# A change to a kernel

A Trainium2 kernel in raw Bass. Each change is traced through the code before it is run; then its result is given, and at the end why.

## The inputs

From the reference program:

~~~python
kernel_name = 'mk_xattn_ffn_d4_seqx_r8_65de11'
~~~

The reference program's inputs, by name, type and shape:

~~~text
x: float32 [2, 256, 512]
ctx_4096: float32 [2, 512, 512]
mask_1x1xSxS2_ff0: float32 [1, 1, 256, 512]
L0_xattn_x1_scale: float32 [1]
L0_xattn_x1_zp: float32 [1]
L0_xattn_x2_scale: float32 [1]
L0_xattn_x2_zp: float32 [1]
L0_ffn_qweight: int32 [8, 512, 16]
L0_ffn_lut4: float32 [512, 16]
L0_ffn_lut8: float32 [512, 256]
L0_ffn_bias: float32 [512]
L1_xattn_Wq_d: float32 [512, 64]
L1_xattn_W_qk: float32 [64, 512]
L1_xattn_Wkv_d: float32 [512, 32]
L1_xattn_Wv_u: float32 [32, 512]
L1_ffn_w_gate: float32 [1376, 512]
L1_ffn_w_up: float32 [1376, 512]
L1_ffn_w_down: float32 [512, 1376]
L1_ffn_s_gate: float32 [1]
L1_ffn_s_up: float32 [1]
L1_ffn_s_down: float32 [1]
L2_xattn_q_proj_w: float32 [4096, 512]
L2_xattn_k_proj_w: float32 [1024, 512]
L2_xattn_v_proj_w: float32 [1024, 512]
L2_xattn_o_proj_w: float32 [512, 4096]
L2_xattn_q_norm_w: float32 [128]
L2_xattn_k_norm_w: float32 [128]
L2_ffn_router_weight: float32 [64, 512]
L2_ffn_router_bias: float32 [64]
L2_ffn_expert_bias: float32 [64, 512]
L3_xattn_conv_w: float32 [1, 2, 7]
L3_xattn_bn_gamma: float32 [1]
L3_xattn_bn_beta: float32 [1]
L3_ffn_Wb: float32 [512, 512]
L3_ffn_bias: float32 [512]
L3_ffn_Wr: float32 [8, 512]
L3_ffn_A: float32 [8, 16, 512]
L3_ffn_Bm: float32 [8, 512, 16]
~~~

## The kernel

This version passes the check below. Parts that the changes do not touch are left out, as marked.

~~~python
from contextlib import ExitStack
import numpy as np
import concourse.bass as bass
from concourse import mybir
F32, BF16, I32, U16, F32R = mybir.dt.float32, mybir.dt.bfloat16, mybir.dt.int32, mybir.dt.uint16, mybir.dt.float32r
ALU = mybir.AluOpType
ACT = mybir.ActivationFunctionType
AX = mybir.AxisListType
P = 128
B, SEQ, D = 2, 256, 512
CTX = 512
TILES = B * SEQ // P
TPB = SEQ // P
KT = D // P
CTILES = B * CTX // P
# ... lines 16 to 19 left out
class Own:
    def __init__(self, engine, semaphore):
        self.engine, self.semaphore, self.count = engine, semaphore, 0
    def __call__(self, instruction):
        instruction.then_inc(self.semaphore, 1)
        self.count += 1
    def wait(self):
        self.engine.wait_ge(self.semaphore, self.count)
class Core:
    def __init__(self, nc, stack):
        self.nc, self.stack, self.norms, self.turned, self.label = nc, stack, 0, 0, ""
        self.used, self.stale = [], []
        sb = self.sbuf
        self.x = sb("x", [P, TILES, D], F32)
        self.xn = sb("xn", [P, TILES, D], F32)
        self.xnT = sb("xnT", [P, KT, TILES * P], F32)
        self.ctxT = sb("ctxT", [P, KT, B * CTX], F32)
        self.ident = sb("ident", [P, P], F32)
        self.ident16 = sb("ident16", [P, P], BF16)
        self.ones = sb("ones", [P, P], F32)
        self.minus_half = sb("minus_half", [P, 8], F32)
        self.stats = sb("stats", [P, TILES, 6], F32)
        self.meanvar = sb("meanvar", [P, TILES, 2], F32)
        self.varep = sb("varep", [P, TILES], F32)
        self.rstd = sb("rstd", [P, TILES], F32)
        bisection_buffers(self)
        self.bank = [stack.enter_context(nc.psum_tensor(f"bank{i}", [P, 512], F32)) for i in range(BANKS)]
        self.vown = Own(nc.vector, self.keep("vector_own"))
        self.pown = Own(nc.gpsimd, self.keep("gpsimd_own"))
        self.aown = Own(nc.scalar, self.keep("scalar_own"))
        self.variance_ready = self.keep("variance_ready")
        self.rstd_ready = self.keep("rstd_ready")
        self.xn_ready = self.keep("xn_ready")
        self.xnT_in_psum = self.keep("xnT_in_psum")
        self.down_psum = self.keep("down_psum")
        self.last_updated = self.keep("last_updated")
        self.down_scale = self.sbuf("down_scale", [P, TILES], F32)
        self.xnT_ready = self.keep("xnT_ready")
        self.x_loaded = self.keep("x_loaded")
        self.tile_variance = self.keep("tile_variance")
        self.tile_rstd = self.keep("tile_rstd")
        self.tile_xn = self.keep("tile_xn")
        self.tile_norms = 0
        self.ctxT_loaded = self.keep("ctxT_loaded")
    def sbuf(self, name, shape, dtype, stack=None, side="left"):
        return (stack or self.stack).enter_context(self.nc.sbuf_tensor(self.label + name, shape, dtype, side=side))
# ... lines 66 to 68 left out
    def begin(self, layer):
        self.label = layer.__name__ + "_"
# ... lines 71 to 74 left out
    def keep(self, name):
        return self.stack.enter_context(self.nc.semaphore(name))
def at(step, per, c):
    i, offset = step
    return per * offset + c if i is None else i * (2 * per) + (per * offset + c)
def after(step, steps=1):
    return step[0], step[1] + steps
def is_start(step):
    return step[0] is None and step[1] == 0
class LoopOwn:
    def __init__(self, engine, semaphore, i, per, base):
        self.engine, self.semaphore, self.i, self.per, self.base, self.count = engine, semaphore, i, per, base, 0
    def __call__(self, instruction):
        instruction.then_inc(self.semaphore, 1)
        self.count += 1
# ... lines 90 to 95 stand in the diff
    def __call__(self, instruction):
        instruction.then_inc(self.semaphore, 1)
        self.count += 1
    def wait(self):
        self.engine.wait_ge(self.semaphore, at(self.step, self.per, self.count))
# ... lines 101 to 103 left out
def norm_statistics(k):
    v = k.nc.vector
    for t in range(TILES):
        k.vown(v.bn_stats(k.stats[:, t, :], k.x[:, t, :]))
    k.vown.wait()
    for t in range(TILES):
        k.vown(v.bn_aggr(k.meanvar[:, t, :], k.stats[:, t, :]))
    k.vown.wait()
    v.tensor_scalar(k.varep[:, :], k.meanvar[:, :, 1], EPS, None, ALU.add).then_inc(k.variance_ready, 1)
def norm_rows(k, n, halves=None):
    v = k.nc.vector
    v.wait_ge(k.rstd_ready, n + 1)
    for t in range(TILES):
        to, source = k.xn[:, t, :], k.x[:, t, :]
        if halves is not None:
# ... lines 119 to 140 left out
def tile_norms_vector(k, n, ready=None):
    v, own = k.nc.vector, k.vown
    done = {}
    def stats(t):
        if ready is not None:
# ... lines 146 to 148 left out
    def aggregate(t):
        v.wait_ge(own.semaphore, done["s", t])
        own(v.bn_aggr(k.meanvar[:, t, :], k.stats[:, t, :]))
        done["a", t] = own.count
    def variance(t):
        v.wait_ge(own.semaphore, done["a", t])
        v.tensor_scalar(k.varep[:, t:t + 1], k.meanvar[:, t, 1:2], EPS, None, ALU.add).then_inc(k.tile_variance, 1)
    def rows(t):
# ... lines 157 to 176 left out
    v, own = k.nc.vector, k.vown
# ... lines 178 to 199 left out
class TernaryWeights:
    PIECES = [(GATE, f, P, INNER) for f in range(KT)] + [(UP, f, P, INNER) for f in range(KT)] + \
# ... lines 202 to 204 left out
    def __init__(self, k, stack, dram, scratch):
        sb = lambda name, shape, dtype: k.sbuf("tw_" + name, shape, dtype, stack)
        small = lambda name, shape, dtype: k.sbuf("tw_" + name, shape, dtype)
        self.dram, self.scratch = dram, scratch
        self.total = small("total", [P, len(self.PIECES)], F32)
        self.sums = small("sums", [P, 3], F32)
        self.bound = small("bound", [P, 2, 3], F32)
        self.winv = small("winv", [P, 3], F32)
        self.wscale = small("wscale", [P, 3], F32)
        self.scales = small("scales", [P, 3], F32)
        self.raw = sb("raw", [P, 2, PIECE], F32)
        self.rounded = sb("rounded", [P, 2, PIECE], BF16)
        names = ("scales_loaded", "zeroed", "summed", "total_psum", "totals_taken", "bounds_ready", "rounded_ready")
        self.scales_loaded, self.zeroed, self.summed, self.total_psum, self.totals_taken, self.bounds_ready, \
            self.rounded_ready = (k.keep("tw_" + x) for x in names)
        self.loaded = [k.keep(f"tw_loaded{p}") for p in range(2)]
        self.stored = [k.keep(f"tw_stored{p}") for p in range(2)]
# ... lines 222 to 225 left out
def ternary_load(k, i, loads_before):
    tw, sp = k.ternary, k.nc.sync
    w, f, rows, width = tw.PIECES[i]
# ... lines 229 to 245 left out
def ternary_sums_scalar(k, i):
    tw, a = k.ternary, k.nc.scalar
    _, _, rows, width = tw.PIECES[i]
# ... lines 249 to 252 left out
    a.activation(raw, raw, ACT.Abs, accum_out=tw.total[0:rows, i:i + 1]).then_inc(tw.summed, 1)
def ternary_sums_vector(k, i):
    tw, v = k.ternary, k.nc.vector
    _, _, rows, width = tw.PIECES[i]
# ... lines 257 to 264 left out
def ternary_bounds_vector(k, bank):
# ... lines 266 to 269 left out
        last = k.vown(v.tensor_reduce(tw.sums[:, w:w + 1], bank[:, tw.FIRST_OF[w]:tw.FIRST_OF[w + 1]], AX.X, ALU.add))
    k.vown.wait()
    v.engine_nop().then_inc(tw.totals_taken, 1)
    k.vown(v.tensor_scalar(tw.sums[:, :], tw.sums[:, :], 1.0 / (INNER * D), None, ALU.mult))
    k.vown.wait()
    k.vown(v.tensor_scalar(tw.bound[:, 0, :], tw.sums[:, :], EPS, None, ALU.add))
    k.vown(v.tensor_tensor(tw.wscale[:, :], tw.sums[:, :], tw.scales[:, :], ALU.mult))
    k.vown.wait()
    k.vown(v.reciprocal(tw.winv[:, :], tw.bound[:, 0, :]))
    k.vown(v.tensor_scalar(tw.bound[:, 1, :], tw.bound[:, 0, :], -1.0, None, ALU.mult))
    k.vown.wait()
# ... lines 281 to 284 left out
    for i, (w, f, rows, width) in enumerate(tw.PIECES):
# ... lines 286 to 296 left out
def ternary_round_sync(k):
    tw, sp = k.ternary, k.nc.sync
    count = len(tw.PIECES)
    def store(i):
        w, f, rows, width = tw.PIECES[i]
# ... lines 302 to 306 left out
        sp.dma_start(ternary_of(tw.scratch[w], w, f, rows, width, 3 * P), source).then_inc(tw.stored[n % 2], 16)
    sp.wait_ge(tw.summed, count)
# ... lines 309 to 317 left out
def layer0(k, dram):
# ... lines 319 to 323 left out
    PLANES, BITS = 4, 32
# ... lines 325 to 328 left out
    CODES = 2 ** PLANES
    OT = D // P
    with ExitStack() as s:
# ... lines 332 to 360 left out
        S_ = {x: k.sem(f"l0_{x}") for x in names}
# ... lines 362 to 364 left out
        with nc.Block(no_gpsimd_drain=True) as block:
            @block.sync
            def _(sp):
# ... lines 368 to 375 left out
                sp.dma_start(k.ctxT[:, :, :], dram["ctxT"].rearrange("(f p) r -> p f r", p=P)).then_inc(k.ctxT_loaded, 16)
# ... lines 377 to 379 left out
            def _(g):
# ... lines 381 to 414 left out
            def _(v):
# ... lines 416 to 419 left out
                def choose(o):
                    v.wait_ge(S_["leaves_ready"], o + 1)
                    if o in BY_POOL:
                        v.wait_ge(S_["leaves_pool"], list(BY_POOL).index(o) + 1)
                    left = tree[:, o % BUFFERS, :, :]
                    for level in range(1, PLANES):
                        step = 2 ** (level - 1)
                        count = CODES // 2 // (2 * step)
# ... lines 428 to 495 left out
            def _(a):
# ... lines 497 to 569 left out
            def _(pe):
# ... lines 571 to 668 left out
class ContextParts:
    def __init__(self, k, stack):
        self.parts = k.sbuf("context_parts", [P, 2, KT, B * CTX], F32R, stack, side="right")
        self.high, self.low = k.keep("context_high"), k.keep("context_low")
def context_split(k):
    c, g = k.context, k.nc.gpsimd
    for f in range(KT):
        g.tensor_copy(c.parts[:, 0, f, :], k.ctxT[:, f, :]).then_inc(c.high, 1)
        g.wait_ge(c.high, f + 1)
        g.tensor_tensor(c.parts[:, 1, f, :], k.ctxT[:, f, :], c.parts[:, 0, f, :], ALU.subtract).then_inc(c.low, 1)
class LatentWeights:
    def __init__(self, k, stack):
        sb = lambda name, shape, dtype: k.sbuf("l1_" + name, shape, dtype, stack)
        self.wq = sb("wq", [P, KT, 2 * LQ], F32)
        self.wkv = sb("wkv", [P, KT, P], F32)
        self.raw_v = sb("raw_v", [P, D], F32)
        self.raw_qk = sb("raw_qk", [P, HEADS1 * P], F32)
        self.wqk = sb("wqk", [P, 2, HEADS1 * P], F32R)
        self.wv = sb("wv", [P, D], F32R)
        self.keysT = sb("keysT", [P, B, CTX], F32R)
        self.qk_loaded, self.ctx_loaded, self.wq_loaded, self.wqk_high, self.wqk_low, self.wv_high, self.keys_psum, \
            self.keys_high = (k.keep("l1w_" + x) for x in ("qk_loaded", "ctx_loaded", "wq_loaded", "wqk_high", "wqk_low",
                                                           "wv_high", "keys_psum", "keys_high"))
# ... lines 692 to 703 left out
def layer1_attention(k, dram):
# ... lines 705 to 708 left out
    HEADS, HD = HEADS1, D // HEADS1
    SCALE = LKV ** -0.5
    QUADS = HEADS // 4
    UNITS = TILES * HEADS
# ... lines 713 to 718 left out
    with ExitStack() as s:
# ... lines 720 to 730 left out
        k.flags = k.xn[:, 3, :].bitcast(BF16).rearrange("p (j c) -> p j c", j=2)
# ... lines 732 to 735 left out
        S_ = {x: k.sem(f"l1a_{x}") for x in names}
        S, T, O, Q, X = k.bank[0:3], k.bank[3:5], k.bank[5], k.bank[6], k.bank[7]
        first = k.bank[0:2]
# ... lines 739 to 747 left out
        with nc.Block(no_gpsimd_drain=True) as block:
            @block.sync
            def _(sp):
# ... lines 751 to 753 left out
            def _(g):
# ... lines 755 to 760 left out
            def _(pe):
# ... lines 762 to 830 left out
                for b in range(B):
                    pe.wait_ge(k.xnT_ready, TILES * m + TPB * (b + 1))
                    rows = slice(b * SEQ, (b + 1) * SEQ)
# ... lines 834 to 865 left out
            def _(v):
# ... lines 867 to 920 left out
                counts = 0
# ... lines 922 to 965 left out
            def _(a):
# ... lines 967 to 971 left out
                def exponentials(u):
# ... lines 973 to 975 left out
                    a.activation(probs[:, u % 4, :], S[u % 3][:, :], ACT.Exp, bias=negmax[:, tile(u), head(u):head(u) + 1],
                                 accum_out=sums[:, tile(u), head(u):head(u) + 1]).then_inc(S_["probs_ready"], 1)
# ... lines 978 to 1012 left out
def layer1_ffn(k, dram):
# ... lines 1014 to 1020 left out
    with ExitStack() as s:
# ... lines 1022 to 1046 left out
        half = lambda h: slice(h * TPB, (h + 1) * TPB)
        G, U, T, O = k.bank[0:2], k.bank[2:4], k.bank[4:6], k.bank[6:8]
        with nc.Block(no_gpsimd_drain=True) as block:
            @block.sync
            def _(sp):
# ... lines 1052 to 1061 left out
            def _(g):
# ... lines 1063 to 1068 left out
            def _(a):
# ... lines 1070 to 1073 left out
                for t in range(TILES):
                    a.wait_ge(k.tile_xn, TILES * n + t + 1)
                    a.activation(t1[:, t, :], k.xn[:, t, :], ACT.Abs, accum_out=beta[:, t:t + 1]).then_inc(beta_ready, 1)
                x4T_copy(0)
                x4T_copy(1)
                def x8T_copy(t):
                    for half, (first, last) in enumerate(((0, 8), (8, IT))):
                        a.wait_ge(x8T_psum, 2 * t + half + 1)
                        rows = P if half == 0 else TAIL
# ... lines 1083 to 1108 left out
            def _(v):
# ... lines 1110 to 1190 left out
            def _(pe):
# ... lines 1192 to 1201 left out
                def turn8(t):
                    pe.wait_ge(x8_ready, t + 1)
                    for f in range(IT):
                        rows = P if f < IT - 1 else TAIL
                        half = f // 8
                        if f % 8 == 0 and t >= 1:
                            pe.wait_ge(x8T_ready, 2 * (t - 1) + half + 1)
# ... lines 1209 to 1226 left out
                def down(t):
# ... lines 1228 to 1231 left out
                    for f in range(IT):
                        rows = P if f < IT - 1 else TAIL
# ... lines 1234 to 1261 left out
class GroupWeights:
    def __init__(self, k, stack, dram):
        sb = lambda name, shape, dtype: k.sbuf("l2_" + name, shape, dtype, stack)
        self.sp = k.nc.sync
        self.ctxT2 = k.context.parts
        self.wq = sb("wq2", [P, 2, KT, GW2], F32R)
        self.wkv = sb("wkv2", [P, 2, KT, 2 * HD2], F32R)
        self.raw_kv = sb("raw_kv", [P, KT, 2 * HD2], F32)
        self.raw_q = sb("raw_qo", [P, KT, GW2], F32)
        self.wq_dram = dram["wqT"].rearrange("(f p) (g c) -> g p f c", p=P, c=GW2)
        self.wkv_dram = dram["wkvT"].rearrange("(f p) (g c) -> g p f c", p=P, c=2 * HD2)
        self.kv_loaded, self.q_loaded, self.kv_high, self.q_high, self.kv_low, self.q_low = (k.keep("l2w_" + x) for x in (
            "kv_loaded", "q_loaded", "kv_high", "q_high", "kv_low", "q_low"))
# ... lines 1275 to 1284 left out
        last = g.tensor_tensor(gw.wkv[:, 1, f:f + 2], gw.raw_kv[:, f:f + 2, :], gw.wkv[:, 0, f:f + 2], ALU.subtract)
# ... lines 1286 to 1290 left out
        last = g.tensor_tensor(gw.wq[:, 1, f], gw.raw_q[:, f, :], gw.wq[:, 0, f], ALU.subtract)
# ... lines 1292 to 1300 left out
def layer2_attention(k, dram):
    nc, n, gw = k.nc, k.tile_norms - 1, k.group_weights
    HEADS, GROUPS, HD, REP, GW = 32, GROUPS2, HD2, REP2, GW2
    STEPS = GROUPS * B
    UNITS = REP * TPB
    PAIRS = REP
    CHUNKS = 1 + TPB
    KV = CPB // 2
    COPIES = KV + TPB
# ... lines 1310 to 1320 stand in the diff
        wo = k.sbuf("wo2", [P, 2, REP, D], F32R, s)
        raw_o = gw.raw_q
        rows = k.xn
        k.flags = k.xn[:, 3, :].bitcast(BF16).rearrange("p (j c) -> p j c", j=2)
        masked = k.xnT[:, 0:2, :]
# ... lines 1326 to 1332 left out
        values = k.sbuf("values2", [P, 2, CTILES, HD], F32R, s)
# ... lines 1334 to 1337 left out
        probsT = k.sbuf("probsT2", [P, 2, 2, CPB, SEQ], F32R, s)
        statistics = k.stats[:, :, :].rearrange("p t s -> p (t s)")
        negmax, sums, inverse = (statistics[:, j * UNITS:(j + 1) * UNITS] for j in range(3))
        names = ("mask_loaded", "o_loaded", "o_high", "o_low", "xnT_psum", "xnT_high", "xnT_low",
                 "keyscale_ready", "stepped", "kv_psum", "q_psum", "rows_copied",
# ... lines 1343 to 1349 stand in the diff
        batch = lambda step: step[1] % B
        def group(step):
            i, offset = step
            return offset // 2 if i is None else i + offset // 2
        def kv_bank(step, j):
            return (S if is_start(step) else J)[j]
        def chunk_rows(step, c):
            return probs[:, 2, :] if is_start(step) and c == KEYS else rows[:, c, :]
        def added(step, c):
            return at(after(step), TPB, c)
        def headed(step, c):
            return at(after(step), 2, c)
        def turned(step, c):
            b, source = batch(step), R[:, :]
            if c == KEYS:
# ... lines 1365 to 1370 stand in the diff
                def load_o(group):
                    sp.dma_start(raw_o[:, :, :], wo_dram[group]).then_inc(S_["o_loaded"], 16)
                def spread_inverse(step):
                    sp.wait_ge(S_["inverse_ready"], at(step, 1, 1))
                    sp.dma_start(k.inverse_dram[:, :], inverse).then_inc(S_["inverse_stored"], 16)
                    sp.wait_ge(S_["inverse_stored"], at(step, 16, 16))
                    sp.dma_start(spread, k.inverse_dram.rearrange("q u -> (q u)").unsqueeze(0)
                                 .broadcast_to([P, P * UNITS])).then_inc(S_["spread_loaded"], 16)
                def run(step, last=False):
                    if step[1] % 2 == 1:
                        if not last:
                            sp.wait_ge(gw.kv_low, group(step) + 2)
                            gw.load_kv(group(step) + 2)
                        sp.wait_ge(gw.q_low, group(step) + 2)
                        load_o(group(step))
                        if not last:
                            sp.wait_ge(S_["o_low"], 2 * group(step) + 2)
                            gw.load_q(group(step) + 2)
                    spread_inverse(step)
# ... lines 1390 to 1397 left out
                run((None, 0))
                with sp.Fori(0, STEPS // 2 - 1) as i:
                    run((i, 1))
                    run((i, 2))
                run((None, STEPS - 1), last=True)
# ... lines 1403 to 1406 left out
            def _(g):
# ... lines 1408 to 1414 left out
                def o_weights_low(step, half):
                    heads = slice(half * REP // 2, (half + 1) * REP // 2)
                    if half == 0:
# ... lines 1418 to 1420 left out
                def norm(step, own, c):
                    g.wait_ge(S_["rows_copied"], at(step, COPIES, KV if c == KEYS else KV + c + 1))
                    g.sem_inc(S_["stepped"], 1)
# ... lines 1424 to 1430 left out
                def scale_heads(step, j):
                    heads = slice(2 * j, 2 * j + 2)
# ... lines 1433 to 1436 left out
                    factors = spread.rearrange("p (q u) -> p u q", u=UNITS)[:, 2 * TPB * j:2 * TPB * (j + 1), :]
                    g.tensor_tensor(now, now, factors, ALU.mult).then_inc(S_["mix_scaled"], 1)
                    g.wait_ge(S_["out_added"], added(after(step, -1), TPB))
                    g.wait_ge(S_["mix_scaled"], at(step, 2, j + 1))
                    g.sem_inc(S_["stepped"], 1)
                    g.tensor_copy(headsT[:, 0, heads, :], mixed[:, heads, :]).then_inc(S_["heads_high"], 1)
# ... lines 1443 to 1459 stand in the diff
                        return
# ... lines 1461 to 1467 stand in the diff
                g.sem_inc(S_["heads_low"], 2)
                own = StepOwn(g, S_["gpsimd_steps"], start, 2 * CHUNKS)
                tile_norm_gpsimd(k, n, 2)
# ... lines 1471 to 1481 stand in the diff
            @block.tensor
            def _(pe):
                def product(out, stationary, moving, half=None):
                    count = len(stationary)
                    tiles = range(count) if half is None else range(count)[half * count // 2:(half + 1) * count // 2]
                    for f in tiles:
                        for x, (a, b) in enumerate(PARTS):
                            last = pe.matmul(out, stationary[f][a], moving[f][b], start=f == 0 and x == 0,
                                             stop=f == count - 1 and x == 2)
                    return last
                def project_kv(step, j, h):
                    if j == 0 and h == 0:
                        pe.wait_ge(gw.kv_low, group(step) + 1)
                    if h == 0 and step[0] is None and step[1] == 1:
                        pe.wait_ge(S_["rows_copied"], KV + j + 1)
                    elif h == 0:
                        pe.wait_ge(S_["rows_copied"], at(after(step, -1), COPIES, KV + j + 1))
                        pe.wait_ge(S_["out_added"], added(after(step, -3), j + 1))
# ... lines 1500 to 1505 left out
                def project_q(step, t, half):
                    if half == 0 and t == 0:
                        pe.wait_ge(gw.q_low, group(step) + 1)
                    if half == 0 and not is_start(step):
                        pe.wait_ge(S_["values_low"], at(step, KV, t + 1))
                    token = (batch(step) * TPB + t) * P
                    if half == 0 and is_start(step):
                        pe.wait_ge(k.last_updated, t + 1)
                        pe.wait_ge(S_["xnT_low"], t + 1)
                    last = product(J[t][:, :],
                                   [[xnT2[:, a, f, token:token + P] for a in range(2)] for f in range(KT)],
                                   [[wq[:, b, f, :] for b in range(2)] for f in range(KT)], half)
                    if half == 1:
                        last.then_inc(S_["q_psum"], 1)
                def project_out(step, t, half, drained=None):
                    if t == 0:
                        pe.wait_ge(S_["o_low"], 2 * group(step) + half + 1)
                        pe.wait_ge(S_["heads_low"], headed(step, half + 1))
                    if half == 0 and drained is not None:
                        pe.wait_ge(S_["rows_copied"], at(drained, COPIES, KV + t + 1))
                    elif half == 0:
                        pe.wait_ge(S_["out_added"], added(after(step, -1), t + 1))
                    token = t * P
                    last = product(J[t][:, :],
                                   [[headsT[:, a, h, token:token + P] for a in range(2)] for h in range(REP)],
                                   [[wo[:, x, h, :] for x in range(2)] for h in range(REP)], half)
                    if half == 1:
                        last.then_inc(S_["out_psum"], 1)
# ... lines 1534 to 1541 left out
                def scores(step, u):
                    h, q = u // TPB, u % TPB
                    if not is_start(step) or u >= 2:
                        pe.wait_ge(S_["max_ready"], at(step, UNITS, u - 1))
# ... lines 1546 to 1553 left out
                def turn_probs(step, u):
                    if not is_start(step) or u >= 2:
                        pe.wait_ge(S_["probsT_low"], at(step, UNITS, u - 1))
                    pe.wait_ge(S_["exp_ready"], at(step, UNITS, u + 1))
# ... lines 1558 to 1561 left out
                def mix(step, p):
                    if not is_start(step) or p >= 1:
                        pe.wait_ge(S_["mix_copied"], at(step, PAIRS, p))
                    pe.wait_ge(S_["probsT_low"], at(step, UNITS, 2 * p + 2))
# ... lines 1566 to 1569 left out
                def fill(step, u, first, last):
                    following, before = after(step), after(step, -1)
# ... lines 1572 to 1586 left out
                    if not first:
                        drained = None if last else following
                        if u == 5:
                            project_out(before, 0, 0, drained)
                        if u == 6:
                            project_out(before, 0, 1, drained)
                        if u == 7:
                            project_out(before, 1, 0, drained)
                            project_out(before, 1, 1, drained)
                def run(step, first=False, last=False):
                    following, before = after(step), after(step, -1)
                    for u in range(UNITS):
                        fill(step, u, first, last)
                        turn_probs(step, u)
                        if u + 2 < UNITS:
                            scores(step, u + 2)
                        elif not last:
                            scores(following, u + 2 - UNITS)
                        if u == 0 and not first:
                            mix(before, PAIRS - 1)
                        if u == 2:
                            mix(step, 0)
                        if u == 5:
                            mix(step, 1)
                        if u == 6:
                            mix(step, 2)
                        if not last and u in (4, 5, 6):
                            turn_rows(following, TURNS[u - 4])
                start, final = (None, 0), (None, STEPS - 1)
# ... lines 1616 to 1622 left out
                pe.sem_inc(S_["kv_psum"], 1)
# ... lines 1624 to 1649 left out
            def _(a):
                def sum_squares(c, h, source):
                    return a.activation(squares[:, h, :], source, ACT.Square,
                                        accum_out=ssq[:, c, h:h + 1])
# ... lines 1654 to 1675 left out
                def rowsT_high(step, c):
                    a.wait_ge(S_["rowsT_psum"], at(step, CHUNKS, TURNS.index(c) + 1))
# ... lines 1678 to 1682 left out
                def exponentials(step, u):
                    a.wait_ge(S_["max_ready"], at(step, UNITS, u + 1))
                    if u >= 3:
                        a.wait_ge(S_["probsT_psum"], at(step, UNITS, u - 2))
                    elif not is_start(step):
                        a.wait_ge(S_["probsT_psum"], at(step, UNITS, min(u - 1, 0)))
                    a.activation(probs[:, u % 3, :], masked[:, u % 2, :], ACT.Exp, bias=negmax[:, u:u + 1],
                                 scale=-1.0, accum_out=sums[:, u:u + 1]).then_inc(S_["exp_ready"], 1)
                def probsT_high(step, u):
                    p = u // 2
                    a.wait_ge(S_["probsT_psum"], at(step, UNITS, u + 1))
# ... lines 1694 to 1697 left out
                def copy_mixed(step, p):
                    a.wait_ge(S_["mix_psum"], at(step, PAIRS, p + 1))
                    a.wait_ge(S_["heads_low"], headed(after(step, -1), p // 2 + 1))
# ... lines 1701 to 1714 left out
                def run(step, first=False, last=False):
                    following, before = after(step), after(step, -1)
                    odd = step[1] % 2 == 1
                    for u in range(UNITS):
                        if u == 1 and not first:
                            copy_mixed(before, PAIRS - 1)
                        if not last:
                            if u in (2, 3):
                                copy_kv(following, u - 2)
                            if u == 4:
                                copy_q(following, 0)
                            if u in (5, 6, 7):
                                rowsT_high(following, TURNS[u - 5])
                            if u == 5:
                                copy_q(following, 1)
                        if u in (3, 6, 7):
                            copy_mixed(step, (3, 6, 7).index(u))
                        if u + 1 < UNITS:
                            exponentials(step, u + 1)
                        elif not last:
                            exponentials(following, 0)
                        probsT_high(step, u)
                        if odd and u == 1:
                            o_weights_high(step)
                        if not odd and u == 4:
                            kv_weights_high(group(step) + 1)
                        if not odd and u in (5, 6):
                            q_weights_high(group(step) + 1, u - 5)
                start, final = (None, 0), (None, STEPS - 1)
# ... lines 1744 to 1760 left out
                run(start, first=True)
                with a.Fori(0, STEPS // 2 - 1) as i:
                    run((i, 1))
                    run((i, 2))
                run(final, last=True)
                copy_mixed(final, PAIRS - 1)
            @block.vector
            def _(v):
# ... lines 1769 to 1773 left out
                def rowsT_low(step, c):
                    v.wait_ge(S_["rowsT_high"], at(step, CHUNKS, TURNS.index(c) + 1))
# ... lines 1776 to 1781 left out
                def maximum(step, u):
                    v.wait_ge(S_["scores_psum"], at(step, UNITS, u + 1))
                    if not is_start(step) or u >= 2:
                        v.wait_ge(S_["exp_ready"], at(step, UNITS, u - 1))
                    v.sem_inc(S_["stepped"], 1)
                    v.tensor_tensor_reduce(masked[:, u % 2, :], S[u % 2][:, :], mask[:, u % TPB, :], -1.0, 3.4e38,
                                           ALU.add, ALU.min, negmax[:, u:u + 1]).then_inc(S_["max_ready"], 1)
                def invert(step):
                    v.wait_ge(S_["exp_ready"], at(step, UNITS, UNITS))
                    v.wait_ge(S_["heads_low"], headed(after(step, -1), 2))
                    v.reciprocal(inverse, sums).then_inc(S_["inverse_ready"], 1)
                def probsT_low(step, u):
                    p = u // 2
                    v.wait_ge(S_["probsT_high"], at(step, UNITS, u + 1))
                    columns = slice(u % 2 * P, (u % 2 + 1) * P)
                    v.tensor_tensor(probsT[:, 1, p % 2, :, columns], T[u % 2][:, :].rearrange("p (c q) -> p c q", c=CPB),
                                    probsT[:, 0, p % 2, :, columns], ALU.subtract).then_inc(S_["probsT_low"], 1)
                def add_out(step, t):
                    v.wait_ge(S_["out_psum"], at(step, TPB, t + 1))
                    tile = batch(step) * TPB + t
# ... lines 1802 to 1816 stand in the diff
                            rowsT_low(following, TURNS[u - 5])
                        if u + 1 < UNITS:
                            maximum(step, u + 1)
                        elif not last:
                            maximum(following, 0)
                        if not last:
                            if u in (2, 3):
                                values_low(following, u - 2)
                            if u == 5:
# ... lines 1826 to 1842 stand in the diff
                    v.tensor_tensor(xnT2[:, 1, :, t * P:(t + 1) * P], T[t % 2][:, :].rearrange("p (f c) -> p f c", f=KT),
                                    xnT2[:, 0, :, t * P:(t + 1) * P], ALU.subtract).then_inc(S_["xnT_low"], 1)
                def last_update(t):
                    v.wait_ge(k.down_psum, t + 1)
                    v.scalar_tensor_tensor(k.x[:, t, :], J[t - TPB][:, :], k.down_scale[:, t:t + 1], k.x[:, t, :],
# ... lines 1848 to 1851 left out
                turned_low(0)
                last_update(3)
                turned_low(1)
                tile_rows_vector(k, n, 2)
                tile_variance_vector(k, 3)
# ... lines 1857 to 1891 stand in the diff
    k.found = k.sbuf("found", [P, CTILES], I32)
# ... lines 1893 to 1898 stand in the diff
def row_tile(ctxT, r):
    return ctxT[:, r // B, r % B * CTX:(r % B + 1) * CTX]
def bisection_start_count(k, own, j):
    own.wait()
    for r in (2 * j, 2 * j + 1):
        own(k.nc.vector.tensor_scalar(k.flags[:, r % 2], row_tile(k.ctxT, r), 0.0, 0.0, ALU.is_ge, ALU.add,
                                      accum_out=k.counts[:, r:r + 1]))
def bisection_start_update(k, own):
    v = k.nc.vector
    bit, mask = k.bits[:, 0, :], k.bits[:, 1, :]
    own(v.memset(k.set_bit[:, :], -1))
    own(v.memset(bit, 2 ** 30))
    own.wait()
    own(v.tensor_scalar(k.flip[:, :], k.counts[:, :], float(TOPK), None, ALU.is_lt))
    own(v.tensor_scalar(k.candidate[:, :], k.set_bit[:, :], 1, None, ALU.logical_shift_right))
    own.wait()
    own(v.tensor_scalar(mask, k.flip[:, :], -1.0, None, ALU.mult))
    own.wait()
    own(v.tensor_scalar(k.found[:, :], mask, 31, None, ALU.logical_shift_left))
    own(v.tensor_tensor(mask, mask, k.candidate[:, :], ALU.bitwise_xor))
# ... lines 1919 to 1921 left out
    own(v.tensor_tensor(k.candidate[:, :], k.found[:, :], mask, ALU.bitwise_or))
FRONT_COUNTS = 2
def first_flags(k):
    return k.xnT[:, 0, :].bitcast(BF16).rearrange("p (j c) -> p j c", j=2)
def bisection_count(k, own, j, flags=None):
    own.wait()
# ... lines 1928 to 1941 stand in the diff
    own.wait()
    if piece == 0:
        for j in two:
            own(v.tensor_scalar(k.flags[:, j], row[j], limit[:, r + j:r + j + 1], 0.0, ALU.is_gt, ALU.add,
                                accum_out=k.above[:, r + j:r + j + 1]))
    if piece == 1:
        for j in two:
            own(v.tensor_scalar(row[j][:, SEQ:2 * SEQ], row[j][:, 0:SEQ], limit[:, r + j:r + j + 1], None, ALU.is_equal))
        own(v.tensor_scalar(k.left[:, r:r + 2], k.above[:, r:r + 2], -1.0, float(TOPK), ALU.mult, ALU.add))
    if piece == 2:
        for j in two:
            own(v.tensor_tensor_scan(row[j][:, 0:SEQ], row[j][:, SEQ:2 * SEQ], row[j][:, SEQ:2 * SEQ], 0.0, ALU.add, ALU.max))
    if piece == 3:
        for j in two:
            own(v.scalar_tensor_tensor(row[j][:, SEQ:2 * SEQ], row[j][:, 0:SEQ], k.left[:, r + j:r + j + 1],
                                       row[j][:, SEQ:2 * SEQ], ALU.is_le, ALU.mult))
    if piece == 4:
        for j in two:
# ... lines 1960 to 1965 stand in the diff
    own.wait()
    own(v.scalar_tensor_tensor(k.enough[:, :], k.counts[:, :], float(TOPK), k.flip[:, :], ALU.is_ge, ALU.not_equal))
    own.wait()
    own(v.tensor_tensor(k.set_bit[:, :], k.enough[:, :], bit, ALU.mult))
    own.wait()
    own(v.tensor_tensor(k.found[:, :], k.found[:, :], k.set_bit[:, :], ALU.bitwise_or))
    own(v.tensor_scalar(k.bits[:, :, :], k.bits[:, :, :], 1, None, ALU.logical_shift_right))
    own.wait()
    own(v.tensor_tensor(k.candidate[:, :], k.found[:, :], lower, ALU.bitwise_or))
TAPS = 7
HALF = TAPS // 2
def tail(k, dram):
# ... lines 1978 to 1985 left out
    with ExitStack() as s:
# ... lines 1987 to 2031 left out
        S_ = {x: k.sem(f"tail_{x}") for x in names}
# ... lines 2033 to 2036 left out
        with nc.Block(no_gpsimd_drain=True) as block:
            @block.sync
            def _(sp):
# ... lines 2040 to 2057 left out
            def _(g):
# ... lines 2059 to 2069 left out
            def _(pe):
# ... lines 2071 to 2111 left out
                for j, (blk, c) in enumerate((blk, c) for blk in (1, 0, 2) for c in range(2)):
                    first, end = max(0, 1 - blk), min(KT, KT + 1 - blk)
# ... lines 2114 to 2157 left out
                for t in range(TILES):
                    pe.matmul(last_bank(t)[:, :], lowT[:, t * P:(t + 1) * P], bm[:, :],
                              start=False, stop=True, skip_group_check=True).then_inc(S_["out_psum"], 1)
            @block.vector
            def _(v):
# ... lines 2163 to 2311 left out
                for t in range(TILES):
                    v.wait_ge(S_["out_psum"], t + 1)
                    v.tensor_tensor(k.x[:, t, :], last_bank(t)[:, :], k.x[:, t, :], ALU.add).then_inc(S_["x_done"], 1)
            @block.scalar
            def _(a):
# ... lines 2317 to 2336 left out
                for b in range(B):
                    for branch in range(BRANCHES):
                        a.wait_ge(S_["parts_ready"], 2 * b + branch + 1)
                        for f in range(KT):
                            last = a.activation(gated[:, branch, f, b, :], parts[:, branch, f, b, :], ACT.Copy,
                                                accum_out=features[:, 1, f, branch, b:b + 1])
# ... lines 2343 to 2359 left out
def build(nc, dram, out):
# ... lines 2361 to 2363 left out
    with ExitStack() as stack:
        k = Core(nc, stack)
        k.inverse_dram = inverse
        def run(*layers):
            for layer in layers:
                k.begin(layer)
                layer(k, dram)
# ... lines 2371 to 2412 left out
        for row in range(P):
# ... lines 2414 to 2422 left out
def kernel(**inputs):
# ... lines 2424 to 2429 left out
    for name, a in layout({n: _np.asarray(v) for n, v in inputs.items()}).items():
        arrays[f"in_{name}"] = a
        dram[name] = nc.dram_tensor(f"in_{name}", a.shape, _mybir.dt.from_np(a.dtype), kind="ExternalInput").ap()
# ... lines 2433 to 2435 left out
~~~

## The check

Each version is built for the chip and then run in the instruction-level simulator with its race detector on. The run must end, and the outputs must be finite and agree with the reference within bounds. A version can fail by a data race, a semaphore race, a deadlock, NaN or inf, wrong values, a read of memory that it has not written, or a refusal by the build. The simulator fills memory that was never written with NaN and refuses most reads of bytes that still belong to an earlier tile. The race detector takes semaphore waits and drains, with what follows from them, as order. Queue order serves between TensorE's matmuls and transposes, except in the row-tile case below; on another engine it does not order a compute instruction's write after an earlier compute instruction's read, whatever the distance. It also counts as data races, when nothing orders them, two engines on one PSUM bank and 32-partition quadrant, reads included; two matmuls from different row tiles of one tiling mode into one bank and quadrant; and two Pool instructions in which different Q7 cores both read or both write the same 16 partitions, the cores being counted from each operand's start partition. A wait on an engine's compute instruction covers its earlier compute instructions. Most reads of SBUF or PSUM bytes last written under another tensor's name are refused, padding included.

## Change 1, to the kernel above

~~~diff
--- before.py
+++ after.py
@@ -90,6 +90,15 @@
     def wait(self):
         value = self.base + self.count
         self.engine.wait_ge(self.semaphore, value if self.i is None else self.i * self.per + value)
+class Steps:
+    def __init__(self, engine, semaphore, step, per, first):
+        self.engine, self.semaphore, self.step, self.per, self.count = engine, semaphore, step, per, first
+    def __call__(self, instruction):
+        instruction.then_inc(self.semaphore, 1)
+        self.count += 1
+    def wait(self, but=0):
+        if self.step[0] is not None or self.count > but:
+            self.engine.wait_ge(self.semaphore, at(self.step, self.per, self.count - but))
 class StepOwn:
     def __init__(self, engine, semaphore, step, per):
         self.engine, self.semaphore, self.step, self.per, self.count = engine, semaphore, step, per, 0
@@ -1310,11 +1319,13 @@
     SCALE = HD ** -0.5
     KEYS = TPB
     TURNS = (KEYS, 0, 1)
-    CHOICE = {STEPS - 2: (0,), STEPS - 1: (2, 4, 6)}
-    OWN_START, OWN_STEP = BISECT_PER_ROUND - 2 * FRONT_COUNTS, 2 * BISECT_PER_ROUND
-    OWN_AT = {x: OWN_START + OWN_STEP * x for x in (0, 1, 2, STEPS - 3, STEPS - 2)}
-    OWN_AT[STEPS - 1] = OWN_AT[STEPS - 2] + BISECT_PER_ROUND + CHOICE_COUNT
-    OWN_END = OWN_AT[STEPS - 1] + 3 * CHOICE_COUNT
+    COUNTS_AT = (0, 3, 5, 8, 10, 13, 15, 18, 20)
+    HALF_ROUNDS = COUNTS_AT[-1] // HALF_ROWS
+    SEARCHED = 2 * (BITS - 2)
+    WHOLE, REST = divmod(SEARCHED, HALF_ROUNDS)
+    LOOPS = (WHOLE - 1) // 2
+    CHOICE = {STEPS - 4 + j: 2 * j for j in range(4)}
+    CHOICE_AT = (0, 1, 2, 3, 5)
     with ExitStack() as s:
         ctxT2, wq, wkv = gw.ctxT2, gw.wq, gw.wkv
         xnT2 = k.sbuf("xnT2", [P, 2, KT, TILES * P], F32R, s)
@@ -1343,7 +1354,7 @@
                  "gpsimd_steps", "rows_normed", "rowsT_psum", "rowsT_high", "rowsT_low", "values_high",
                  "values_low", "scores_psum", "max_ready", "exp_ready", "inverse_ready", "inverse_stored", "spread_loaded",
                  "probsT_psum", "probsT_high", "probsT_low", "mix_psum", "mix_copied", "mix_scaled", "heads_high",
-                 "heads_low", "out_psum", "out_added", "bisection")
+                 "heads_low", "out_psum", "out_added", "rows_counted", "search_updated", "choice")
         S_ = {x: k.sem(f"l2a_{x}") for x in names}
         S, T, V, R, J = k.bank[0:2], k.bank[2:4], k.bank[4], k.bank[5], k.bank[6:8]
         wo_dram = dram["woT"].rearrange("(g h p) c -> g p h c", p=P, h=REP)
@@ -1365,6 +1376,13 @@
                 return [keysT[:, part, b * CTX:(b + 1) * CTX] for part in range(2)], source
             return ([queriesT[:, part, :, c * P:(c + 1) * P] for part in range(2)],
                     source.rearrange("p (h q) -> p h q", h=REP))
+        def half_rounds(step):
+            i, offset = step
+            return HALF_ROUNDS if i is not None or offset < WHOLE else REST if offset == WHOLE else 0
+        def search_steps(j):
+            return BEGIN_STEPS + UPDATES * (2 + j)
+        def half_of(step, j):
+            return (HALF_ROUNDS * step[1] + j) % 2
         with nc.Block(no_gpsimd_drain=True) as block:
             @block.sync
             def _(sp):
@@ -1443,17 +1461,29 @@
                     g.wait_ge(S_["heads_high"], at(step, 2, j + 1))
                     g.tensor_tensor(headsT[:, 1, heads, :], mixed[:, heads, :], headsT[:, 0, heads, :], ALU.subtract)\
                      .then_inc(S_["heads_low"], 1)
+                def last_bit(step, j):
+                    return step[1] == WHOLE and j >= REST - 2
+                def updates(step, j):
+                    shorter = UPDATES - LAST_UPDATE if last_bit(step, j - 1) else 0
+                    return Steps(g, S_["search_updated"], step, UPDATES * HALF_ROUNDS, search_steps(j) - shorter)
+                def update_half(step, j):
+                    if j < half_rounds(step):
+                        g.wait_ge(S_["rows_counted"], at(step, COUNTS_AT[-1], HALF_ROWS * (2 + j)))
+                        search_update(k, updates(step, j), half_of(step, j), last_bit(step, j), S_["stepped"])
                 def run(step, first=False, last=False):
                     following, before = after(step), after(step, -1)
                     odd = step[1] % 2 == 1
                     own = StepOwn(g, S_["gpsimd_steps"], following, 2 * CHUNKS)
                     if not first:
+                        update_half(before, 4)
                         scale_heads(before, 0)
                         scale_heads(before, 1)
+                    update_half(step, 0)
                     if odd:
                         o_weights_low(step, 0)
                     if not last:
                         norm(following, own, KEYS)
+                    update_half(step, 1)
                     if odd:
                         o_weights_low(step, 1)
                     if last:
@@ -1461,7 +1491,9 @@
                     norm(following, own, 0)
                     if not odd:
                         kv_weights_low(step)
+                    update_half(step, 2)
                     norm(following, own, 1)
+                    update_half(step, 3)
                     if not odd:
                         q_weights_low(step)
                 start = (None, 0)
@@ -1471,11 +1503,17 @@
                 norm(start, own, KEYS)
                 tile_norm_gpsimd(k, n, 3)
                 norm(start, own, 0)
+                search_begin(k, Steps(g, S_["search_updated"], start, UPDATES * HALF_ROUNDS, 0))
+                search_update(k, updates(start, -2), 0, False, S_["stepped"])
                 norm(start, own, 1)
+                g.wait_ge(S_["rows_counted"], HALF_ROWS)
+                search_update(k, updates(start, -1), 1, False, S_["stepped"])
                 run(start, first=True)
-                with g.Fori(0, STEPS // 2 - 1) as i:
+                with g.Fori(0, LOOPS) as i:
                     run((i, 1))
                     run((i, 2))
+                for x in range(2 * LOOPS + 1, STEPS - 1):
+                    run((None, x))
                 run((None, STEPS - 1), last=True)
                 for j in range(2):
                     scale_heads((None, STEPS - 1), j)
@@ -1802,15 +1840,11 @@
                     v.tensor_tensor(k.x[:, tile, :], J[t][:, :], k.x[:, tile, :], ALU.add).then_inc(S_["out_added"], 1)
                 def run(step, first=False, last=False):
                     following, before = after(step), after(step, -1)
-                    own = LoopOwn(v, S_["bisection"], step[0], 2 * OWN_STEP, OWN_AT[step[1]])
-                    pairs = CHOICE.get(step[1], ())
-                    pieces = [(r, piece) for r in pairs for piece in range(CHOICE_PIECES)]
-                    chosen_from = 4 if step[1] == STEPS - 2 else 0 if pairs else UNITS
+                    rows = HALF_ROWS * half_rounds(step)
+                    own = Steps(v, S_["rows_counted"], step, COUNTS_AT[-1], HALF_ROWS)
                     for u in range(UNITS):
                         if u:
                             probsT_low(step, u - 1)
-                        elif not first:
-                            probsT_low(before, UNITS - 1)
                         if u == UNITS - 1:
                             invert(step)
                         if not last and u in (6, 7):
@@ -1826,17 +1860,16 @@
                                 rowsT_low(following, KEYS)
                         if not first and u == 7:
                             add_out(before, 0)
-                        if u < chosen_from:
-                            bisection_count(k, own, u % 4)
-                            if u % 4 == 3:
-                                bisection_update(k, own)
-                        else:
-                            units = UNITS - chosen_from
-                            at_u = [(x - chosen_from) * len(pieces) // units for x in (u, u + 1)]
-                            for r, piece in pieces[at_u[0]:at_u[1]]:
-                                choose_piece(k, own, r, piece)
+                        for x in range(*(min(c, rows) for c in COUNTS_AT[u:u + 2])):
+                            j, row = divmod(x, HALF_ROWS)
+                            if row == 0:
+                                v.wait_ge(S_["search_updated"], at(step, UPDATES * HALF_ROUNDS, search_steps(j - 1)))
+                            row_count(k, own, HALF_ROWS * half_of(step, j) + row)
+                        if step[1] in CHOICE and u in CHOICE_AT:
+                            choose_piece(k, choosing, CHOICE[step[1]], CHOICE_AT.index(u))
                     if not first:
                         add_out(before, 1)
+                    probsT_low(step, UNITS - 1)
                 start, final = (None, 0), (None, STEPS - 1)
                 def turned_low(t):
                     v.wait_ge(S_["xnT_high"], t + 1)
@@ -1857,35 +1890,37 @@
                 v.wait_ge(S_["mask_loaded"], 48)
                 v.scalar_tensor_tensor(keyscale[:, 0:1], weights[:, 0:1], SCALE, weights[:, 1:2], ALU.mult, ALU.mult)\
                  .then_inc(S_["keyscale_ready"], 1)
-                own = LoopOwn(v, S_["bisection"], None, 2 * OWN_STEP, 0)
+                own, choosing = Steps(v, S_["rows_counted"], start, COUNTS_AT[-1], 0), Own(v, S_["choice"])
                 values_low(start, 0)
                 values_low(start, 1)
                 tile_rows_vector(k, n, 3)
                 rowsT_low(start, KEYS)
-                for j in range(FRONT_COUNTS, 4):
-                    bisection_count(k, own, j, first_flags(k))
+                for r in range(HALF_ROWS, CTILES):
+                    row_count(k, own, r, first_flags(k))
                 rowsT_low(start, 0)
                 turned_low(2)
                 turned_low(3)
                 own.wait()
                 maximum(start, 0)
                 rowsT_low(start, 1)
-                bisection_update(k, own)
                 v.sem_inc(S_["out_added"], TPB)
                 run(start, first=True)
-                with v.Fori(0, STEPS // 2 - 2) as i:
+                with v.Fori(0, LOOPS) as i:
                     run((i, 1))
                     run((i, 2))
-                run((None, STEPS - 3))
-                run((None, STEPS - 2))
+                for x in range(2 * LOOPS + 1, STEPS - 1):
+                    if x in CHOICE:
+                        v.wait_ge(S_["search_updated"], search_steps(SEARCHED) - 2 * (UPDATES - LAST_UPDATE))
+                    run((None, x))
                 run(final, last=True)
-                probsT_low(final, UNITS - 1)
                 for t in range(TPB):
                     add_out(final, t)
                 v.wait_ge(S_["out_added"], TPB * (STEPS + 1))
-                v.wait_ge(S_["bisection"], OWN_END)
+                choosing.wait()
 TOPK = 154
-BISECT_PER_ROUND = 8 + 5
+BITS = 31
+HALF_ROWS = 4
+BEGIN_STEPS, UPDATES, LAST_UPDATE = 2, 5, 3
 def bisection_buffers(k):
     k.flip = k.sbuf("flip", [P, CTILES], F32)
     k.counts = k.sbuf("counts", [P, CTILES], F32)
@@ -1893,6 +1928,9 @@
     k.candidate = k.sbuf("candidate", [P, CTILES], I32)
     k.bits = k.sbuf("bits", [P, 2, CTILES], I32)
     k.enough = k.sbuf("enough", [P, CTILES], F32)
+    k.sign = k.sbuf("sign", [P, CTILES], I32)
+    k.half_bit = k.sbuf("half_bit", [P, CTILES], I32)
+    k.move = k.sbuf("move", [P, CTILES], I32)
     k.set_bit = k.sbuf("set_bit", [P, CTILES], I32)
     k.above = k.sbuf("above", [P, CTILES], F32)
     k.left = k.sbuf("left", [P, CTILES], F32)
@@ -1928,14 +1966,10 @@
     for r in (2 * j, 2 * j + 1):
         own(k.nc.vector.tensor_scalar((k.flags if flags is None else flags)[:, r % 2], row_tile(k.ctxT, r), k.candidate[:, r:r + 1].bitcast(F32), 0.0,
                                       ALU.is_gt, ALU.add, accum_out=k.counts[:, r:r + 1]))
-def bisection_rounds(k, rounds):
-    for _ in range(rounds):
-        for j in range(4):
-            bisection_count(k, k.vown, j)
-        bisection_update(k, k.vown)
-    k.vown.wait()
-CHOICE_PIECES = 5
-CHOICE_COUNT = 2 + 3 + 2 + 2 + 2
+def row_count(k, own, r, flags=None):
+    own.wait(but=1)
+    own(k.nc.vector.tensor_scalar((k.flags if flags is None else flags)[:, r % 2], row_tile(k.ctxT, r), k.candidate[:, r:r + 1].bitcast(F32), 0.0,
+                                  ALU.is_gt, ALU.add, accum_out=k.counts[:, r:r + 1]))
 def choose_piece(k, own, r, piece):
     v, two, limit = k.nc.vector, (0, 1), k.found[:, :].bitcast(F32)
     row = [row_tile(k.ctxT, r + j) for j in two]
@@ -1960,6 +1994,28 @@
             own(v.tensor_tensor(row[j][:, 0:SEQ], k.flags[:, j, 0:SEQ], row[j][:, SEQ:2 * SEQ], ALU.add))
 def chosen(k, b):
     return k.ctxT[:, :, b * CTX:b * CTX + SEQ]
+def search_begin(k, own):
+    g, tested = k.nc.gpsimd, 2.0 ** (BITS - 2)
+    own(g.tensor_scalar(k.sign[:, :], k.flip[:, :], -2.0, 1.0, ALU.mult, ALU.add))
+    own(g.tensor_scalar(k.half_bit[:, :], k.flip[:, :], -tested, 0.5 * tested, ALU.mult, ALU.add))
+def search_update(k, own, half, last, stepped):
+    g, rows = k.nc.gpsimd, slice(HALF_ROWS * half, HALF_ROWS * (half + 1))
+    bit, move, candidate = (k.sign if last else k.half_bit)[:, rows], k.move[:, rows], k.candidate[:, rows]
+    own.wait()
+    g.sem_inc(stepped, 1)
+    if last:
+        own(g.tensor_scalar(move, k.counts[:, rows], float(TOPK), None, ALU.is_ge))
+    else:
+        own(g.tensor_scalar(k.above[:, rows], k.counts[:, rows], float(TOPK), -0.5, ALU.is_ge, ALU.add))
+        own.wait()
+        g.sem_inc(stepped, 1)
+        own(g.tensor_scalar(move, k.above[:, rows], 2.0, None, ALU.mult))
+    own.wait()
+    own(g.tensor_tensor(move, move, bit, ALU.mult))
+    own.wait()
+    own(g.tensor_tensor(k.found[:, rows] if last else candidate, candidate, move, ALU.add))
+    if not last:
+        own(g.tensor_scalar(bit, bit, 0.5, None, ALU.mult))
 def bisection_update(k, own):
     v = k.nc.vector
     bit, lower = k.bits[:, 0, :], k.bits[:, 1, :]
~~~

### Trace

1. The diff in order.
 - `Steps`: a counter with `wait(but)`.
 - Constants: COUNTS_AT, HALF_ROUNDS, SEARCHED, WHOLE, REST, LOOPS, CHOICE and CHOICE_AT replace the OWN_* ones.
 - Semaphores: `rows_counted`, `search_updated` and `choice` replace `bisection`.
 - Helpers: `half_rounds`, `search_steps`, `half_of`.
 - Pool: `update_half` calls in `run`, a new preamble, Fori over LOOPS plus unrolled steps.
 - Vector: `row_count` and choice pieces in `run`, `probsT_low(...,7)` moved, loops resplit, last wait changed.
 - Buffers: `sign`, `half_bit`, `move` added (32 bytes per partition each); `bisection_rounds` removed.
 - `search_begin` and `search_update` work on candidate, above, move, half_bit, found.

2. Numbers. UNITS = REP*TPB = 8 with TPB 2 gives REP 4, GROUPS 8, STEPS 16, CTILES 8. HALF_ROUNDS = 20//4 = 5, SEARCHED = 2*29 = 58, WHOLE 11, REST 3, LOOPS 5. Steps 0..10 do 55 half rounds and step 11 does 3, making 58. The loop covers steps 1..10, and `range(11, 15)` then the last run cover the rest. CHOICE is {12:0, 13:2, 14:4, 15:6}, so all four pairs are chosen.

3. Does the search test the right bits? The old layer-2 code ran one round in the preamble, two in each of steps 0..13, and one in step 14: 30 rounds, bits 29..0. The new code has updates -2 and -1 (one round), then 29 rounds, again 30. `tested` = 2^29 matches the first bit.

4. Is the moving candidate equal to the old one? In the old form the lower part is bit-1 for a positive threshold and bit for a negative one, as `mask ^ 0x7fffffff` shifted right gives. Positive: an accepted bit b takes F+b-1 to F+b+b/2-1, a refused one to F+b/2-1, a move of ±b/2. The initial `half_bit` is 2^28 = b/2. Negative: counts below TOPK enlarge the magnitude, so counts ≥ TOPK moves by -b/2, and `-tested + 0.5*tested` = -2^28 gives that. Adding to the int32 pattern changes the magnitude under the sign bit. This agrees.

5. The last bit. Each half has 29 non-last updates with half_bit 2^28 down to 1, then one last update. Positive: candidate is F, found is F+1 or F, and `is_ge * sign` adds 1 or 0. Negative: candidate is F|1, and counts ≥ TOPK takes one off. Last updates are h = 56 and 57, which are j = 1, 2 of step 11, and `j >= REST - 2` is j >= 1. Correct.

6. Exactness on Pool. The Trainium skill (GPSIMD Engine Reference) says a tensor_tensor add with inputs and output all one 32-bit integer dtype is exact and wrapping, while the ordinary path is fp32. `candidate + move` is all I32. The multiplies are ±1 or 0 by powers of two, exact in fp32. The fraction from halving 1 lands in half_bit after its last use. No Pool operand is in PSUM.

7. Semaphore arithmetic, Pool. `search_begin` gives 2. Update -2 starts at `search_steps(-2)` = 2 and increments 5 times to 7: above, move, multiply, add, bit. Update -1 starts at 7 and ends at 12. In step s update j begins at 25s + 12 + 5j. A middle trip (i=2, offset 1): 2*50 + 25 + 12 = 137 for j=0, and step 5 gives 125 + 12 = 137. For step 11, j=2, `shorter` = 2 because update 1 made 3 increments. The total is 2 + 58*5 + 2*3 = 298; the vector wait is 2 + 5*60 - 4 = 298.

8. Row counts. The preamble counts rows 4..7, value 4. Update j waits 20s + 4(2+j), which is 4 plus (j+1)*4 rows in the step. The final need is 220 + 16 = 236, and 4 + 58*4 = 236. Update -1 waits for 4. Half parity: 5s+j modulo 2 uses step[1], and 10i is even, so loop form agrees.

9. Can a count read a candidate being changed? Rows for j wait `search_steps(j-1)`, the state before update j-1, so update j-2, the last on this half, has completed. The concurrent update j-1 touches the other four columns. Pool's reads of `counts` for j-2 are also complete, closing the write after read. Candidate's overwrite by update j waits on the rows that read it.

10. `wait(but=1)` and flags. Successive rows alternate `r % 2`, so the same flags slot was used two rows ago; waiting for count-1 covers it. A new `Steps` per step starts at 4 + 20s, the true total. In the preamble the first two rows wait for nothing and use different slots; `own.wait()` waits for 4 before `maximum(start, 0)` overwrites xnT slice 0. In `run`, flags is xn[:, 3, :], whose normal row was turned and is covered by `turned_low(3)`.

11. First reads on Pool. flip, counts 0..3 and candidate were written by Vector before this point; Pool has passed `tile_norm_gpsimd(k, n, 3)`, whose handshake is with later Vector variance work. Its inner lines are not printed. sign and half_bit are written whole before the update, which waits for 2.

12. Moved `probsT_low(step, 7)`. It formerly was the first act of the next run, right after `add_out(before, 1)`; it now ends the run, in the same sequence. For the last step it stood just after the run. No order changes.

13. Could Pool and Vector lock? Vector waits at x=0, 4, 8, 12, 16, in u = 0, 1, 3, 4, 6.
 - x=4 needs update 4 of the step before, first on Pool in this run, and its rows are done.
 - x=8 needs update 0, behind `scale_heads(before, 1)`. That needs ACT's `copy_mixed(before, 3)` at u=1 and PE's mix at u=0, which need maximum(step,1) and probsT_low(before,7), both issued earlier on Vector.
 - x=12 needs update 1, behind norm(following, KEYS), which needs copy_kv at ACT u=3. ACT needs maximum(step,3), issued at Vector u=2.
 - x=16 needs update 2, behind norm 0 and, on even steps, kv weights made high by ACT at u=4.
 - rowsT_low(following, 1) at u=7 needs norm(following, 1), which stands before update 3. Update 3 needs x=15, at u=6.
 No cycle appears in printed lines. The invert wait on heads_low is met early too.

14. Preamble order: norm(start, 1) does not wait on the counts, and Vector's counts precede rowsT_low(start, 0), which needs only norm 0. The first run needs 7 and 12, both supplied.

15. Choice. Steps 12..14 wait for 298 first; Pool's last update itself waited for all 236 rows, so flags, above and ctxT are free. Step 15 follows in Vector order after those waits. Each piece begins with `own.wait()` on `choice`. ctxT is overwritten earlier than before; the printed layer-2 products read `gw.ctxT2`, the context parts. `choosing.wait()` ends the block.

16. Names. `rows` inside Vector's run is local and does not hide xn for the other functions. Users of the removed names in left-out lines cannot be seen. Growth is about 96 bytes per partition.

17. Weighing. No fault follows from the printed lines. The riskiest new access is Pool's rewrite of candidate beside Vector's row counts; the wait on `search_updated` at `search_steps(j - 1)` and Pool's wait on `rows_counted` close it. The version is forecast to pass, with leftover risk in unseen lines.

Verdict before the run: it passes the check (chance of passing: 82 in 100).

### Result

The version passed the check. It also gave the right result on a Trainium2 chip.

## Why change 1 passed

A near version deadlocked:

~~~text
DeadlockException: Deadlock detected!
simulate(): machine quiescent with 15 timeline(s) still parked — deadlock:
  Core 0: PL waits for an instruction of its own.
  The program has branches, so an instruction said to be still to come may never run.
  Core 0: PL is stuck at I-3872 (EventSemaphore, just before kernel.py:2004): l2a_search_updated (Sem196) is 295 and must be >= 297. PL I-3873 (TensorScalarPtr, kernel.py:2004) would add 1, but comes 1 instruction after this wait, on the same engine; 2 more instructions would add to it.
[cut]
~~~

From that version to this one:

~~~diff
--- before.py
+++ after.py
@@ -1462,10 +1462,13 @@
                     g.tensor_tensor(headsT[:, 1, heads, :], mixed[:, heads, :], headsT[:, 0, heads, :], ALU.subtract)\
                      .then_inc(S_["heads_low"], 1)
+                def last_bit(step, j):
+                    return step[1] == WHOLE and j >= REST - 2
                 def updates(step, j):
-                    return Steps(g, S_["search_updated"], step, UPDATES * HALF_ROUNDS, search_steps(j))
+                    shorter = UPDATES - LAST_UPDATE if last_bit(step, j - 1) else 0
+                    return Steps(g, S_["search_updated"], step, UPDATES * HALF_ROUNDS, search_steps(j) - shorter)
                 def update_half(step, j):
                     if j < half_rounds(step):
                         g.wait_ge(S_["rows_counted"], at(step, COUNTS_AT[-1], HALF_ROWS * (2 + j)))
-                        search_update(k, updates(step, j), half_of(step, j), step[1] == WHOLE and j >= REST - 2, S_["stepped"])
+                        search_update(k, updates(step, j), half_of(step, j), last_bit(step, j), S_["stepped"])
                 def run(step, first=False, last=False):
                     following, before = after(step), after(step, -1)
@@ -1908,5 +1911,5 @@
                 for x in range(2 * LOOPS + 1, STEPS - 1):
                     if x in CHOICE:
-                        v.wait_ge(S_["search_updated"], search_steps(SEARCHED) - 4)
+                        v.wait_ge(S_["search_updated"], search_steps(SEARCHED) - 2 * (UPDATES - LAST_UPDATE))
                     run((None, x))
                 run(final, last=True)
@@ -1918,5 +1921,5 @@
 BITS = 31
 HALF_ROWS = 4
-UPDATES, BEGIN_STEPS = 5, 2
+BEGIN_STEPS, UPDATES, LAST_UPDATE = 2, 5, 3
 def bisection_buffers(k):
     k.flip = k.sbuf("flip", [P, CTILES], F32)
~~~

The delicate place is Pool's count on `search_updated`. `Steps` does not carry a count across calls: each `search_update` starts from a computed value. An ordinary update adds 5, but the last-bit form adds 3 (move, multiply, add).

With `WHOLE` 11 and `REST` 3, the last-bit updates are j = 1 and 2 of step 11. Update 0 starts at 25\*11 + 12 = 287 and ends at 292; update 1 ends at 295. Update 2 must therefore wait for 295. `search_steps(j) - shorter` gives 297 - 2 = 295, because `last_bit(step, j - 1)` is true. After it the count is 298, which is what Vector awaits before the choice.

The near version used `search_steps(j)` alone. Its first `own.wait()` asked for 297 at 295, and the next increment, I-3873, stood behind that wait on Pool itself. The message prints exactly those values: 295, "must be >= 297", and two more increments after I-3873. The arithmetic is the code's; the stuck wait is the message's.

Beside this, Vector's `search_steps(j - 1)` wait and Pool's `rows_counted` wait order candidate and counts between the engines.

The trace in hindsight. The forecast was right. Step 7 decided it: it recounted update 2 of step 11, the update at which the near version stopped, with `shorter` = 2, and reached the total 298. Steps 8, 9 and 13 recount correctly.

Step 15 is false in "the printed layer-2 products read `gw.ctxT2`": the printed ones, in `project_q` and `project_out`, read xnT2 with wq and headsT with wo. The product in `project_kv` is left out; of `ctxT2` only the assignments are printed, `self.ctxT2 = k.context.parts` and the one that takes `gw.ctxT2` in `layer2_attention`.

Step 11 rested on unprinted norm lines, and step 16 left possible unseen users of removed names open. The pass settles both, and the earlier overwrite of ctxT, for the checked run.

To carry over. When a semaphore's expected value is computed per call and one form of the helper makes fewer increments, recount the start value of the call that follows the shorter form, as well as the final total.
